# A change to a kernel

A Trainium2 kernel in raw Bass. Each change is traced through the code before it is run; then its result is given, and at the end why.

## The inputs

From the reference program:

~~~python
kernel_name = 'mk_xattn_ffn_d1_seqx_r8_f7d8eb'
~~~

The reference program's inputs, by name, type and shape:

~~~text
x: float32 [32, 56, 128]
ctx_1024: float32 [32, 1500, 128]
mask_BxSxS2_bf1: bool [32, 56, 1500]
L0_xattn_Wk: float32 [128, 128]
L0_xattn_bk: float32 [128]
L0_xattn_Wq: float32 [128, 128]
L0_xattn_bq: float32 [128]
L0_xattn_Wv: float32 [128, 128]
L0_xattn_bv: float32 [128]
L0_xattn_Wo: float32 [128, 128]
L0_xattn_bo: float32 [128]
L0_ffn_gate_w: float32 [128, 8]
L0_ffn_gate_b: float32 [8]
L0_ffn_w1: float32 [8, 128, 512]
L0_ffn_b1: float32 [8, 512]
L0_ffn_w2: float32 [8, 512, 128]
L0_ffn_b2: float32 [8, 128]
~~~

## The kernel

This version passes the check below. Parts that the changes do not touch are left out, as marked.

~~~python
from contextlib import ExitStack
import numpy as np
import concourse.bass as bass
from concourse import mybir
B, S, S2, D = 32, 56, 1500, 128
H, HD = 16, 8
E, FF, TOP_K = 8, 512, 2
CAP = int(1.25 * B * S / E)
FULL, REST, STACK = 2, 32, 4
SLOTS = 128 * FULL + REST
STACKS, RESTS = E // STACK, E // STACK + 1
HIDS = STACK + 1
PAD = 64
PAIRS = B // 2
GP = 2
GROUPS = PAIRS // GP
GT = GP * 2 * PAD
UNITS = 2 * PAIRS
KEYS = S + 1
HP = H // 2
SLAB, SLABS = 32, 4
SH = SLAB // HD
VW = 2 * (HD + 1)
# ... lines 24 to 36 stand in the diff
CHUNKS = [(n, 4) for n in range(0, PAIRS, 4)]
KQ = 4
KCH = 25
N_KCH = S2 // KQ // KCH
WARM_START, WARM_SCATTER, WARM_LANDING = 11, 14, 9
WARM_DRAIN = {16: (4, 5), 17: (6, 5), 18: (4,), 19: (4,), 20: (4,)}
CB_BEFORE, CB_VALID, CB_CAUSAL, CB_BASE, CB_ONE = 128, 256, 384, 384 + S, 384 + S + GP * E
CB = CB_ONE + 128
WQK_LAST, WQK_HEAD, WQK_EXPERT, WQK_TOKEN = 2 * D + 3, 2 * D + 3 + E, 2 * D + 3 + E + SH, 2 * D + 3 + 2 * E + SH
# ... lines 46 to 49 left out
WVO = WVO_BO + D
WG_GATE, WG_CENTRE, WG_BO = D, D + E, 2 * D + E
WG = WG_BO + 1
SCALE = float(1.0 / np.sqrt(np.float32(HD)))
# ... lines 54 to 74 stand in the diff
    if value <= 0:
        return
    eng.wait_ge(sem, value)
def hold(eng, passed):
    eng.sem_inc(passed, 1)
def build(nc, x, x_t, ctx_t, ctx, mask, wqk, wvo, wg, consts_b, w1, b1, w2, b2, out):
    f32, bf16, i32, u8 = mybir.dt.float32, mybir.dt.bfloat16, mybir.dt.int32, mybir.dt.uint8
    ALU, ACT, X = mybir.AluOpType, mybir.ActivationFunctionType, mybir.AxisListType.X
    add, sub, mult = ALU.add, ALU.subtract, ALU.mult
    with ExitStack() as stack:
        def sb(name, shape, dt=f32):
            return stack.enter_context(nc.sbuf_tensor(name, shape, dt))
        def sem(name):
            return stack.enter_context(nc.semaphore(name))
        def dram(name, shape, dt=f32):
            return nc.dram_tensor(name, shape, dt, kind="Internal").ap()
        slots_d = dram("slots_d", (E * SLOTS, REC))
        choice_d = dram("choice_d", (N_DST, D))
        sums_d = dram("sums_d", (KQ * B, D))
        ident = sb("ident", [128, 128])
        warm = sb("warm", [128, 512], bf16)
        cb = sb("cb", [128, CB], bf16)
        ident_b, before, valid = cb[:, 0:128], cb[:, CB_BEFORE:CB_BEFORE + 128], cb[:, CB_VALID:CB_VALID + 128]
        causal, base_row, one_row_b = cb[:, CB_CAUSAL:CB_CAUSAL + S], cb[0:1, CB_BASE:CB_BASE + GP * E], cb[0:1, CB_ONE:CB]
        wqk_s = sb("wqk_s", [128, WQK])
        bk_s, bv_s = wqk_s[:, 2 * D + 1:2 * D + 2], wqk_s[:, 2 * D + 2:2 * D + 3]
        last_slot, head_of = wqk_s[:, WQK_LAST:WQK_LAST + E], wqk_s[:, WQK_HEAD:WQK_HEAD + SH]
        expert_no, token = wqk_s[:, WQK_EXPERT:WQK_EXPERT + E], wqk_s[:, WQK_TOKEN:WQK_TOKEN + PAIRS]
# ... lines 103 to 109 stand in the diff
        wg_s = sb("wg_s", [128, WG])
        gate_c = sb("gate_c", [128, SLAB])
        gate_bo = sb("gate_bo", [128, 1])
        xT = sb("xT", [128, PAIRS * 128])
        gate_xT = sb("gate_xT", [128, 512])
        b1_s = sb("b1_s", [128, E, FC])
        b2_s = sb("b2_s", [128, E, D])
        xs = sb("xs", [128, PAIRS, D])
        x2 = sb("x2", [128, PAIRS, REC])
# ... lines 119 to 124 stand in the diff
        all_gone = sb("all_gone", [1, 1], i32)
        key_sum = sb("key_sum", [128, D])
# ... lines 127 to 133 stand in the diff
        head_keys = [sb(f"head_keys{i}", [128, SH, GT]) for i in range(2)]
        vals = [sb(f"vals{i}", [128, 2 * GP, HP, VW]) for i in range(2)]
        row_max = sb("row_max", [128, GP, H])
        probs = [sb(f"probs{p}", [128, H, PAD]) for p in range(GP)]
# ... lines 138 to 140 left out
        yT = sb("yT", [128, GT])
# ... lines 142 to 149 left out
        earlier = sb("earlier", [128, PAIRS, E], bf16)
# ... lines 151 to 153 left out
        slot_i = sb("slot_i", [128, TOP_K, PAIRS], i32)
# ... lines 155 to 157 left out
        xr = sb("xr", [128, RESTS, REC])
# ... lines 159 to 164 left out
        b2_rest = sb("b2_rest", [128, RESTS, D])
# ... lines 166 to 168 left out
        zeros, empty = sb("zeros", [128, ZC]), sb("empty", [128, ZR, REC])
        chosen = sb("chosen", [128, TOP_K, PAIRS, D])
        keys_c = chosen[:].rearrange("p k n d -> p (k n) d")[:, 0:KCH, :]
        score_p = stack.enter_context(nc.psum_tensor("score_p", [128, SLABS, 512], f32))
        bank = [score_p[:, i, :] for i in range(SLABS)]
        bank += [stack.enter_context(nc.psum_tensor(f"bank{i}", [128, 512], f32)) for i in range(SLABS, 8)]
        named = {b: t[:, :] for b, t in zip("ABCD", bank[4:8])}
        score_v = score_p[:, :, 0:SH * KEYS].rearrange("q i (h k) -> q i h k", k=KEYS)
        x_in = [sem(f"x_in{i}") for i in range(3)]
# ... lines 178 to 197 stand in the diff
        stat2_d, mv2_d, ve2_d, rs2_d = (sem(n) for n in ("stat2_d", "mv2_d", "ve2_d", "rs2_d"))
        logits_d, top_d, top_i_d, onehot_d, ratio_d, weigh_step, weigh_d, taken_d, earlier_d, place, slot_d, token_d, lower_d = (
            sem(n) for n in ("logits_d", "top_d", "top_i_d", "onehot_d", "ratio_d", "weigh_step", "weigh_d", "taken_d", "earlier_d",
                             "place", "slot_d", "token_d", "lower_d"))
        disp_out = sem("disp_out")
        w1_in, w2_in = sem("w1_in"), sem("w2_in")
        xg_in = [sem(f"xg_in{e}") for e in range(E)]
        xgn_d, xrn_d = sem("xgn_d"), sem("xrn_d")
        xgT_d, xgT_ev, up_d, hid_a, hid_v = (sem(n) for n in ("xgT_d", "xgT_ev", "up_d", "hid_a", "hid_v"))
# ... lines 207 to 210 left out
        rest_clear, comb_rest, comb_last = sem("rest_clear"), sem("comb_rest"), sem("comb_last")
# ... lines 212 to 218 left out
        def at(kind, t):
            return named[PLACE[kind, t][0]]
        def wait_filled(eng, kind, t):
            b, i = PLACE[kind, t]
            eng.wait_ge(filled[b], i + 1)
        def wait_emptied(eng, kind, t):
            b, i = PLACE[kind, t]
            eng.wait_ge(emptied[b], i + 1)
        def emptied_by(kind, t):
            return emptied[PLACE[kind, t][0]]
        def tile_in(sems, t):
            return sems[min(t, 2)]
# ... lines 231 to 290 left out
        def _(pool):
            gp = nc.gpsimd
            gp.memset(ident[:], 0.0).then_inc(const_step, 1)
            gp.memset(minus_half[:], -0.5).then_inc(const_step, 1)
            pool.wait_ge(const_step, 2)
            gp.affine_select(out=ident[:], in_=ident[:], compare_op=ALU.not_equal, fill=1.0, base=0,
                             pattern=[[-1, 128]], channel_multiplier=1).then_inc(ident_done, 1)
            gp.memset(minus_one[:], -1.0).then_inc(const_step, 1)
            gp.memset(mean[:], 0.0).then_inc(const_step, 1)
            gp.memset(earlier[:, 0, :], 0.0).then_inc(earlier_d, 1)
            for i in range(2):
# ... lines 302 to 316 stand in the diff
                with pool.If(flag > 0):
                    gp.memset(key_sum[:], 0.0).then_inc(slow_step, 1)
                    quarters = ctx.rearrange("b (w c k) d -> (b w) c k d", w=KQ, k=KCH)
                    with pool.Fori(0, N_KCH) as c:
                        pool.wait_ge(slow_step, c * KCH + 1)
                        pool.dma_start(keys_c, quarters[:, c]).then_inc(slow_dma, 16)
                        pool.wait_ge(slow_dma, c * 16 + 16)
                        hold(pool, passed["pool"])
# ... lines 325 to 343 left out
            def weigh(r):
                first, size = ROUTED[r]
                tiles = slice(first, first + size)
                pool.wait_ge(onehot_d, r + 1)
                pool.wait_ge(ratio_d, first + size)
                gp.tensor_scalar(den[:, tiles], ratio[:, tiles], 1.0, None, add).then_inc(weigh_step, 1)
                pool.wait_ge(weigh_step, 4 * r + 1)
                gp.tensor_tensor(weight[:, 0, tiles], den[:, tiles], minus_one[:, 0:size], ALU.pow).then_inc(weigh_step, 1)
                pool.wait_ge(weigh_step, 4 * r + 2)
                gp.tensor_tensor(weight[:, 1, tiles], weight[:, 0, tiles], ratio[:, tiles], mult).then_inc(weigh_step, 1)
                pool.wait_ge(weigh_step, 4 * r + 3)
                gp.tensor_tensor(shares[:, :, tiles], onehot[:, :, tiles],
                                 weight[:, :, tiles].unsqueeze(3).broadcast_to([128, TOP_K, size, E]), mult).then_inc(weigh_step, 1)
                pool.wait_ge(weigh_step, 4 * r + 4)
                gp.tensor_tensor(x2[:, tiles, WEIGHT:WEIGHT + E], shares[:, 0, tiles], shares[:, 1, tiles], add).then_inc(weigh_d, 1)
            def count(r):
                if r == len(ROUTED) - 1:
                    return
                first, size = ROUTED[r]
                pool.wait_ge(taken_d, r + 1)
# ... lines 364 to 416 stand in the diff
                                      in_offset=None, bounds_check=N_DST - 1, oob_is_err=False).then_inc(sem, 16)
            def send(e, i):
                if e == 0:
                    pool.wait_ge(choices_cleared, 16 * TOP_K)
# ... lines 421 to 436 left out
        def _(act):
            sc = nc.scalar
            act.dma_start(wqk_s[:], wqk).then_inc(wqk_in, 16)
            act.dma_start(m8[:], mask).then_inc(mask_in, 16)
            act.dma_start(cb[:], consts_b).then_inc(consts_in, 16)
            act.dma_start(wvo_s[:], wvo).then_inc(wvo_in, 16)
            act.dma_start(wg_s[:], wg).then_inc(wg_in, 16)
            act.wait_ge(one_done, 1)
            sc.activation(rows_kept[:], one_row[0:1, 0:1], ACT.Exp).then_inc(table_in, 1)
            def empty_queries(t):
                wait_filled(act, "q", t)
# ... lines 448 to 460 stand in the diff
                sc.activation(xnT[t % 2][:], at("norm", t)[:, 0:GT], ACT.Copy).then_inc(emptied_by("norm", t), 1)
            def empty_v(t):
                if t == 0:
                    act.wait_ge(vals_clear, 3)
                wait_filled(act, "v", t)
                if t >= 2:
                    wait_filled(act, "mix", GP * (t - 1) - 1)
                projected = at("v", t)[:, 0:GT].rearrange("k (p h two d) -> k p h two d", p=GP, two=2, d=HD)
                for j in range(2):
                    for to in range(2):
                        last = sc.activation(vals[t % 2][PAD * to:PAD * (to + 1), j:2 * GP:2, :,
                                                         (HD + 1) * to:(HD + 1) * to + HD],
                                             projected[PAD * j:PAD * (j + 1), :, :, to, :], ACT.Copy)
                last.then_inc(emptied_by("v", t), 1)
# ... lines 475 to 480 left out
            def exponential(n):
                if not 0 <= n < PAIRS:
                    return
                for i, half in enumerate(("left", "right")):
                    wait_filled(act, half, n)
                    if n >= 2:
                        wait_filled(act, "mix", n - 2)
                    sc.activation(probsT[n % GP][:, 4 * i:4 * i + 4, :].rearrange("a h q -> a (h q)"), at(half, n), ACT.Exp)\
                        .then_inc(emptied_by(half, n), 1)
            def ratios(n):
                act.wait_ge(top_d, n + 1)
# ... lines 492 to 522 stand in the diff
                    sc.activation(gate_xT[:], at("gate_x", 0), ACT.Identity, bias=gate_bo[:]).then_inc(emptied_by("gate_x", 0), 1)
            act.wait_ge(wb_in, 32)
            act.wait_ge(disp_out, 16 * TOP_K * PAIRS)
            by_expert = slots_d.rearrange("(k c s) r -> k c s r", c=STACK, s=SLOTS)[:, :, 128 * FULL:]
            for k in range(STACKS):
                act.dma_start(xr[:, k], by_expert[k]).then_inc(xr_in, 16)
            act.dma_start(xr[0:REST, STACKS], by_expert[STACKS - 1, STACK - 1]).then_inc(xr_in, 16)
# ... lines 530 to 546 left out
            for c in (1, 3):
                load_upper(act, c)
            for c in (1, 3):
                store(act, c)
# ... lines 551 to 586 stand in the diff
                p = n % GP
# ... lines 588 to 593 stand in the diff
                dve.wait_ge(max_d, n + 1)
                ve.tensor_tensor(probs[p][:].rearrange("q (i h) k -> q i h k", h=SH)[:, :, :, 0:KEYS], score_v,
                                 largest.unsqueeze(3).broadcast_to([128, SLABS, SH, KEYS]), sub).then_inc(sub_d, 1)
            def divide(n):
# ... lines 598 to 600 left out
                wait_filled(dve, "mix", n)
# ... lines 602 to 619 left out
            def choose(n):
# ... lines 621 to 629 left out
                if n in LAST_OF:
                    r = LAST_OF[n]
                    first, size = ROUTED[r]
                    tiles = slice(first, first + size)
# ... lines 634 to 640 left out
            def slots(r):
                first, size = ROUTED[r]
                tiles = slice(first, first + size)
                wait_filled(dve, "rank", r)
                rank = at("rank", r)[:, 0:size * E].rearrange("q (p e) -> q p e", e=E)
                ve.tensor_tensor(over[:, tiles], rank, last_slot.unsqueeze(1).broadcast_to([128, size, E]), ALU.is_gt)\
                    .then_inc(place, 1)
                dve.wait_ge(place, 2 * r + 1)
                ve.scalar_tensor_tensor(slot_e[:, tiles], over[:, tiles], FAR, rank, mult, add).then_inc(emptied_by("rank", r), 1)
                wait_emptied(dve, "rank", r)
                ve.tensor_tensor(slot_k[:, :, tiles], onehot[:, :, tiles],
                                 slot_e[:, tiles].unsqueeze(1).broadcast_to([128, TOP_K, size, E]), mult).then_inc(place, 1)
# ... lines 653 to 664 stand in the diff
                ve.tensor_copy(gate_c[:, 0:E], at("gates", 0)[:, 0:E]).then_inc(emptied_by("gates", 0), 1)
            def gates_folded():
                dve.wait_ge(wvo_in, 16)
                wait_filled(dve, "gate_wo", 0)
                ve.tensor_copy(wvo_s[:, 2 * D:2 * D + E], at("gate_wo", 0)[:, 0:E]).then_inc(emptied_by("gate_wo", 0), 1)
                wait_filled(dve, "gate_bo", 0)
                ve.tensor_copy(gate_bo[:], at("gate_bo", 0)[:, 0:1]).then_inc(gate_bo_d, 1)
                dve.wait_ge(gate_bo_d, 1)
                dve.sem_inc(emptied_by("gate_bo", 0), 1)
# ... lines 674 to 678 left out
                dve.sem_inc(emptied_by("gate_t", 0), 1)
            ve.memset(warm[:], 1.0).then_inc(warm_done, 1)
            ve.memset(one_row[:], 1.0).then_inc(one_done, 1)
            for i in range(2):
                ve.memset(head_keys[i][:].rearrange("p h (b k) -> p h b k", k=PAD)[:, :, :, S], 0.0).then_inc(heads_clear, 1)
            for p in range(GP):
                ve.memset(probs[p][:, :, KEYS:PAD], GONE).then_inc(probs_clear, 1)
            ve.memset(gate_c[:], 0.0).then_inc(gate_clear, 1)
            dve.wait_ge(vals_clear, 2)
            for i in range(2):
                ve.memset(vals[i][0:PAD, :, :, HD], 1.0)
# ... lines 690 to 725 stand in the diff
                    gates_of_x()
                residual(n - 3)
# ... lines 728 to 735 stand in the diff
            def set_rest():
                dve.wait_ge(b2_rest_in, 16 * (E + 1))
                for k in range(RESTS):
                    first = WEIGHT + STACK * min(k, STACKS - 1)
                    ve.tensor_tensor(rest_own[:, k, :], xr[:, k, first:first + STACK], own_expert[:, k, :], mult)\
                        .then_inc(rest_step, 1)
                ve.tensor_tensor(rest_upper[:], xr[:, :, LOWER], row_expert, ALU.is_lt).then_inc(rest_step, 1)
# ... lines 743 to 801 left out
            for c, (n, size) in enumerate(CHUNKS):
                tiles = x2[:, n:n + size, 0:D]
                ve.tensor_tensor(tiles, tiles, chosen[:, 0, n:n + size, :], add).then_inc(lower_add, 1)
            for c, (n, size) in enumerate(CHUNKS):
                dve.wait_ge(upper_in[c], 16)
                dve.wait_ge(lower_add, c + 1)
                tiles = x2[:, n:n + size, 0:D]
                ve.tensor_tensor(tiles, tiles, chosen[:, 1, n:n + size, :], add).then_inc(out_d, 1)
        @block.tensor
        def _(pe):
            mm, tr = nc.tensor.matmul, nc.tensor.transpose
            def take(kind, t):
                b, i = PLACE[kind, t]
                wait(pe, emptied[b], i)
                return named[b]
            def fills(kind, t):
                return filled[PLACE[kind, t][0]]
            def keep_warm(n):
                for _ in range(n):
                    mm(bank[0], warm[:, 0:128], warm[:], start=True, stop=True)
# ... lines 822 to 831 stand in the diff
                last.then_inc(fills("norm", t), 1)
            def project_queries(t):
                if not 0 <= t < GROUPS:
                    return
                wait_emptied(pe, "norm", t)
                mm(take("q", t)[:, 0:GT], wqk_s[:, 0:D], xnT[t % 2][:], start=True, stop=True).then_inc(fills("q", t), 1)
            def project_keys(t):
                if not 0 <= t < GROUPS:
                    return
                pe.wait_ge(tile_in(ctx_in, t), 16)
                mm(take("k", t)[:, 0:2 * GP * S], wqk_s[:, D:2 * D], ctxT[:, 2 * GP * t:2 * GP * (t + 1), 0:S],
                   start=True, stop=True).then_inc(fills("k", t), 1)
            def values(t):
                if not 0 <= t < GROUPS:
# ... lines 846 to 852 stand in the diff
                    last = mm(to[:, D * p:D * (p + 1)], ctxT[:, 2 * n:2 * n + 2].rearrange("c j k -> c (j k)"),
                              wvo_s[:, 0:D], start=True, stop=True)
                last.then_inc(fills("v", t), 1)
            def scores(n):
                if not 0 <= n < PAIRS:
                    return
                t = n // GP
                if n == 0:
                    pe.wait_ge(consts_in, 16)
                    pe.wait_ge(bias_done, 2)
                    pe.wait_ge(heads_clear, 2)
                if n == GP:
                    pe.wait_ge(bias_late, 1)
                    pe.wait_ge(bias_gone, 1)
                wait(pe, sub_d, n)
                for i in range(SLABS):
                    mm(score_v[:, i], ident_b, bias[:, n, 0:KEYS].unsqueeze(1).broadcast_to([128, SH, KEYS]),
                       start=True, stop=False, skip_group_check=True)
# ... lines 871 to 876 stand in the diff
                        lanes = slice(SLAB * i, SLAB * (i + 1))
                        last = mm(score_v[PAD * j:PAD * (j + 1), i], queries[t % 2][lanes, first:first + PAD],
                                  head_keys[t % 2][lanes, :, first:first + KEYS], start=False, stop=True,
                                  skip_group_check=True)
                last.then_inc(score_d, 1)
            def transpose_probs(n):
# ... lines 883 to 888 left out
                for i, half in enumerate(("left", "right")):
                    to = take(half, n)
                    for h in range(4):
                        hp = 4 * i + h
                        last = tr(to[:, 128 * h:128 * (h + 1)], probs[p][:, 2 * hp:2 * hp + 2, :].rearrange("q h k -> q (h k)"),
                                  ident[:])
                    last.then_inc(fills(half, n), 1)
            def mix(n):
# ... lines 897 to 903 left out
                for hp in range(HP):
                    for j in range(2):
                        last = mm(to[PAD * j:PAD * (j + 1), VW * hp:VW * (hp + 1)],
# ... lines 907 to 933 left out
            def gates_centred():
                pe.wait_ge(wg_in, 16)
                mm(take("gates", 0)[:, 0:E], wg_s[:, WG_CENTRE:WG_CENTRE + D], wg_s[:, WG_GATE:WG_GATE + E], start=True, stop=True)\
                    .then_inc(fills("gates", 0), 1)
            def gates_folded():
# ... lines 939 to 941 left out
                for c in range(SLABS):
                    last = mm(to[SLAB * c:SLAB * (c + 1), 0:1], gate_c[:], wg_s[:, WG_BO:WG_BO + 1], start=True, stop=True,
# ... lines 944 to 947 left out
                for c in range(SLABS):
                    last = mm(to[SLAB * c:SLAB * (c + 1), :], gate_c[:], xT[:, 512 * c:512 * (c + 1)], start=True, stop=True,
                              skip_group_check=True)
                last.then_inc(fills("gate_x", 0), 1)
            def gates_of_x():
                wait_emptied(pe, "gate_x", 0)
                to = take("gate_t", 0)
                for i in range(4):
                    last = tr(to[:, 128 * i:128 * (i + 1)], gate_xT[:, 128 * i:128 * (i + 1)], ident[:])
                last.then_inc(fills("gate_t", 0), 1)
            pe.wait_ge(warm_done, 1)
            keep_warm(WARM_START)
            pe.wait_ge(wqk_in, 16)
# ... lines 961 to 993 stand in the diff
                    keep_warm(WARM_DRAIN[n][1])
                if n == 1:
                    gates_folded()
# ... lines 997 to 999 left out
            def transpose_slots(e, i):
# ... lines 1001 to 1004 left out
                for t in range(FULL):
                    last = tr(bank[4 + i][:, 128 * t:128 * (t + 1)], xg[:, e, t, 0:D], ident[:])
                last.then_inc(xgT_d, 1)
            def transpose_rest():
                pe.wait_ge(xrn_d, STACKS)
                for k in range(STACKS):
                    last = tr(bank[6][:, 128 * k:128 * (k + 1)], xr[:, k, 0:D], ident[:])
                last.then_inc(xrT_d, 1)
            def rest(k, experts):
                for f in range(FC):
                    for c, e in enumerate(experts):
                        last = mm(down_rest(k)[REST * c:REST * (c + 1), :], hid[e % HIDS][:, f, 128 * FULL:SLOTS],
# ... lines 1017 to 1066 left out
def kernel(x, ctx_1024, mask_BxSxS2_bf1, L0_xattn_Wk, L0_xattn_bk, L0_xattn_Wq, L0_xattn_bq, L0_xattn_Wv,
# ... lines 1068 to 1108 left out
    for name, a in arrays.items():
        a = np.ascontiguousarray(a)
        feed[f"{name}_in"] = a
        ins.append(nc.dram_tensor(f"{name}_in", a.shape, mybir.dt.from_np(a.dtype), kind="ExternalInput").ap())
# ... lines 1113 to 1116 left out
~~~

## The check

Each version is built for the chip and then run in the instruction-level simulator with its race detector on. The run must end, and the outputs must be finite and agree with the reference within bounds. A version can fail by a data race, a semaphore race, a deadlock, NaN or inf, wrong values, a read of memory that it has not written, or a refusal by the build. The simulator fills memory that was never written with NaN and refuses most reads of bytes that still belong to an earlier tile.

## Change 1, to the kernel above

~~~diff
--- before.py
+++ after.py
@@ -24,13 +24,12 @@
 FC = FF // 128
 WEIGHT, TOKEN, LOWER, MEAN, RSTD = D, D + E, D + E + 1, D + E + 2, D + E + 3
 REC = D + E + 4
-ROUTED = [(n, 2) for n in range(0, PAIRS - 2, 2)] + [(PAIRS - 2, 1), (PAIRS - 1, 1)]
+SINGLE = PAIRS - 4
+ROUTED = [(n, 2) for n in range(0, SINGLE, 2)] + [(n, 1) for n in range(SINGLE, PAIRS)]
+ROUTE_OF = {first + i: r for r, (first, size) in enumerate(ROUTED) for i in range(size)}
 LAST_OF = {first + size - 1: r for r, (first, size) in enumerate(ROUTED)}
-NORMED = [(0, 2), (2, 2), (4, 4), (8, 8)]
-BY_POOL = 4
-ON_VECTOR = 6
 TURNS = PAIRS + 5
-ZR, ZC = 6, 512
+ZR, ZC = 3, 512
 N_DST = TOP_K * PAIRS * 128
 FAR = 8192.0
 GONE = -1.0e30
@@ -54,21 +53,20 @@
 def bank_order():
     uses = {b: [] for b in "ABCD"}
     uses["A"] += [("k", 0)]
-    uses["D"] += [("norm", 0), ("norm", 1)]
-    uses["C"] += [("q", 0), ("gates", 0), ("v", 0)]
-    uses["B"] += [("kept", 0), ("mean", 0), ("gate_wo", 0), ("gate_bo", 0), ("gate_x", 0)]
-    for n in range(TURNS):
+    uses["D"] += [("norm", 0)]
+    uses["C"] += [("q", 0), ("gates", 0)]
+    uses["B"] += [("kept", 0), ("mean", 0), ("v", 0), ("gate_wo", 0), ("gate_bo", 0), ("gate_x", 0)]
+    uses["A"] += [("k", 1), ("norm", 1)]
+    for n in range(1, TURNS):
         g = n // 2
         turn = [("C", "left", n - 1), ("D", "right", n - 1), ("B", "y", n - 2)]
         turn += [("A", "k", g + 1)] if n % 2 == 0 else [("A", "q", g + 1)]
         turn += [("D", "rank", LAST_OF.get(n - 4, -1)), ("C", "mix", n - 1)]
-        turn += [("D", "norm", g + 2)] if n % 2 == 0 else [("A", "v", g + 1)]
-        turn += [("B", "out", n - 2)]
+        turn += [("D", "norm", g + 1)] if n % 2 == 0 else [("A", "v", g + 1)]
+        turn += [("D", "gate_t", 0 if n == 2 else -1), ("B", "out", n - 2)]
         for b, kind, t in turn:
             if 0 <= t < {"k": GROUPS, "q": GROUPS, "v": GROUPS, "norm": GROUPS, "rank": len(ROUTED)}.get(kind, PAIRS):
                 uses[b].append((kind, t))
-        if n == 2:
-            uses["D"].append(("gate_t", 0))
     return {use: (b, i) for b in uses for i, use in enumerate(uses[b])}
 PLACE = bank_order()
 def wait(eng, sem, value):
@@ -103,7 +101,7 @@
         row_expert, own_expert = wqk_s[:, WQK_ROW:WQK_ROW + RESTS], wqk_s[:, WQK_OWN:WQK].rearrange("p (k c) -> p k c", c=STACK)
         bqs = sb("bqs", [128, 1])
         bk_head = sb("bk_head", [128, SH])
-        minus_half, minus_one = sb("minus_half", [128, PAIRS]), sb("minus_one", [128, GP])
+        minus_half, minus_one = sb("minus_half", [128, GP]), sb("minus_one", [128, GP])
         one_row = sb("one_row", [1, 128])
         wvo_s = sb("wvo_s", [128, WVO])
         gate_b, bo_s = wvo_s[:, WVO_GB:WVO_GB + GP * E], wvo_s[:, WVO_BO:WVO]
@@ -119,6 +117,7 @@
         ctxT = sb("ctxT", [128, B, PAD])
         m8 = sb("m8", [128, PAIRS, S], u8)
         mc = sb("mc", [128, PAIRS, S], bf16)
+        mf = sb("mf", [128, PAIRS, S], bf16)
         some = sb("some", [128, PAIRS], bf16)
         bias = sb("bias", [128, PAIRS, PAD], bf16)
         rows_kept = sb("rows_kept", [1, 1])
@@ -127,7 +126,7 @@
         quarter = sb("quarter", [B, KQ, D])
         mean = sb("mean", [B, D])
         stat1, mv1 = sb("stat1", [128, PAIRS, 6]), sb("mv1", [128, PAIRS, 2])
-        ve1, rs1, nb1 = (sb(n, [128, PAIRS]) for n in ("ve1", "rs1", "nb1"))
+        ve1, rs1 = (sb(n, [128, PAIRS]) for n in ("ve1", "rs1"))
         xn = sb("xn", [128, PAIRS, D])
         xnT = [sb(f"xnT{i}", [128, GT]) for i in range(2)]
         queries = [sb(f"queries{i}", [128, GT]) for i in range(2)]
@@ -178,20 +177,21 @@
         ctx_in = [sem(f"ctx_in{i}") for i in range(3)]
         wqk_in, mask_in, wvo_in, wb_in, consts_in, wg_in, xT_in = (
             sem(n) for n in ("wqk_in", "mask_in", "wvo_in", "wb_in", "consts_in", "wg_in", "xT_in"))
-        mean_done, meanT_ev, slow_dma, slow_step = (sem(n) for n in ("mean_done", "meanT_ev", "slow_dma", "slow_step"))
+        mean_done, meanT_ev, meanT_rest, slow_dma, slow_step = (
+            sem(n) for n in ("mean_done", "meanT_ev", "meanT_rest", "slow_dma", "slow_step"))
         slots_cleared, choices_cleared, zeros_done, empties_done = (
             sem(n) for n in ("slots_cleared", "choices_cleared", "zeros_done", "empties_done"))
         passed = {n: sem(f"passed_{n}") for n in ("dve", "pool", "act")}
-        const_step, warm_done, one_done, bias_step, bias_done, bias_late, bias_gone, probs_clear, vals_clear = (
-            sem(n) for n in ("const_step", "warm_done", "one_done", "bias_step", "bias_done", "bias_late", "bias_gone",
+        const_step, warm_done, one_done, mask_d, mf_d, some_d, bias_done, bias_late, bias_gone, probs_clear, vals_clear = (
+            sem(n) for n in ("const_step", "warm_done", "one_done", "mask_d", "mf_d", "some_d", "bias_done", "bias_late", "bias_gone",
                              "probs_clear", "vals_clear"))
         table_in = sem("table_in")
         ident_done, heads_clear, bk_head_done = sem("ident_done"), sem("heads_clear"), sem("bk_head_done")
         flag_step, flag_done, bqs_done = (sem(n) for n in ("flag_step", "flag_done", "bqs_done"))
         gate_clear, gate_c_d, gate_wo_d, gate_bo_d, gate_xT_d, gate_x_d = (
             sem(n) for n in ("gate_clear", "gate_c_d", "gate_wo_d", "gate_bo_d", "gate_xT_d", "gate_x_d"))
-        stat1_d, mv1_d, ve1_d, rs1_d, nb1_d, xn_v, xn_g, xbo_d = (
-            sem(n) for n in ("stat1_d", "mv1_d", "ve1_d", "rs1_d", "nb1_d", "xn_v", "xn_g", "xbo_d"))
+        stat1_d, mv1_d, ve1_d, rs1_d, xn_v, xn_g, xbo_d, keys_v = (
+            sem(n) for n in ("stat1_d", "mv1_d", "ve1_d", "rs1_d", "xn_v", "xn_g", "xbo_d", "keys_v"))
         filled = {b: sem(f"filled_{b}") for b in "ABCD"}
         emptied = {b: sem(f"emptied_{b}") for b in "ABCD"}
         score_d, max_d, sub_d, rden_d = (sem(n) for n in ("score_d", "max_d", "sub_d", "rden_d"))
@@ -302,15 +302,22 @@
                 gp.memset(vals[i][:], 0.0).then_inc(vals_clear, 1)
             gp.memset(zeros[:], 0.0).then_inc(empties_done, 1)
             gp.memset(empty[:], 0.0).then_inc(zeros_done, 1)
-            def power1(i):
-                first, size = NORMED[i]
-                pool.wait_ge(ve1_d, i + 1)
-                gp.tensor_tensor(rs1[:, first:first + size], ve1[:, first:first + size], minus_half[:, 0:size], ALU.pow)\
-                    .then_inc(rs1_d, 1)
-            def normalise(n):
-                i = 2 if n < NORMED[3][0] else 3
-                pool.wait_ge(nb1_d, i - 1)
-                gp.tensor_scalar(xn[:, n, :], xs[:, n, :], rs1[:, n:n + 1], nb1[:, n:n + 1], mult, add).then_inc(xn_g, 1)
+            def keep(tiles):
+                n = tiles.stop - tiles.start
+                gp.tensor_copy(mf[:, tiles, :], m8[:, tiles, :]).then_inc(mf_d, 1)
+                pool.wait_ge(mf_d, 1 if tiles.start == 0 else 2)
+                gp.tensor_tensor(mc[:, tiles, :], mf[:, tiles, :], causal.unsqueeze(1).broadcast_to([128, n, S]), mult)\
+                    .then_inc(mask_d, 1)
+            def power1(t):
+                pairs = slice(GP * t, GP * (t + 1))
+                pool.wait_ge(ve1_d, t + 1)
+                gp.tensor_tensor(rs1[:, pairs], ve1[:, pairs], minus_half[:], ALU.pow).then_inc(rs1_d, 1)
+            def normalise(t):
+                power1(t)
+                pool.wait_ge(rs1_d, t + 1)
+                hold(pool, passed["pool"])
+                for n in range(GP * t, GP * (t + 1)):
+                    gp.tensor_scalar(xn[:, n, :], xs[:, n, :], mv1[:, n, 0:1], rs1[:, n:n + 1], sub, mult).then_inc(xn_g, 1)
             def means():
                 pool.wait_ge(flag_done, 1)
                 flag = pool.value_load(all_gone[0:1, 0:1], min_val=0, max_val=1)
@@ -364,53 +371,51 @@
                 for n in range(first, first + size):
                     pool.wait_ge(earlier_d, n + 1)
                     gp.tensor_tensor(earlier[:, n + 1, :], earlier[:, n, :], taken[:, n, :], add).then_inc(earlier_d, 1)
-            def scatter(r):
-                first, size = ROUTED[r]
+            def scatter(n, k):
+                r = ROUTE_OF[n]
+                if n == 0 and k == 0:
+                    pool.wait_ge(token_d, 1)
+                    pool.wait_ge(slots_cleared, 16)
                 pool.wait_ge(lower_d, r + 1)
-                pool.wait_ge(token_d, 1)
                 pool.wait_ge(weigh_d, r + 1)
                 pool.wait_ge(slot_d, r + 1)
                 hold(pool, passed["pool"])
-                if r == 0:
-                    pool.wait_ge(slots_cleared, 16)
-                for n in range(first, first + size):
-                    for k in range(TOP_K):
-                        gp.indirect_dma_start(
-                            out=slots_d, out_offset=bass.IndirectOffsetOnAxis(ap=slot_i[:, k, n:n + 1], axis=0),
-                            in_=x2[:, n, :], in_offset=None, bounds_check=E * SLOTS - 1,
-                            oob_is_err=False).then_inc(disp_out, 16)
+                gp.indirect_dma_start(
+                    out=slots_d, out_offset=bass.IndirectOffsetOnAxis(ap=slot_i[:, k, n:n + 1], axis=0),
+                    in_=x2[:, n, :], in_offset=None, bounds_check=E * SLOTS - 1, oob_is_err=False).then_inc(disp_out, 16)
             def add_bo(t):
                 gp.tensor_tensor(x2[:, GP * t:GP * (t + 1), 0:D], xs[:, GP * t:GP * (t + 1), :],
                                  bo_s.unsqueeze(1).broadcast_to([128, GP, D]), add).then_inc(xbo_d, 1)
             power1(0)
+            pool.wait_ge(mask_in, 16)
+            pool.wait_ge(consts_in, 16)
+            keep(slice(0, GP))
+            keep(slice(GP, PAIRS))
             pool.wait_ge(zeros_done, 1)
             gp.memset(empty[:, :, TOKEN], FAR).then_inc(empties_done, 1)
-            power1(1)
+            pool.wait_ge(wqk_in, 16)
+            gp.tensor_copy(x2[:, :, TOKEN], token).then_inc(token_d, 1)
             means()
-            power1(2)
-            gp.tensor_copy(x2[:, :, TOKEN], token).then_inc(token_d, 1)
             pool.wait_ge(wvo_in, 16)
-            pool.wait_ge(x_in[2], 16)
-            for n in range(BY_POOL, 2 * BY_POOL):
-                normalise(n)
-            add_bo(0)
-            power1(3)
-            for n in range(2 * BY_POOL, 3 * BY_POOL):
-                normalise(n)
-            add_bo(1)
-            for n in range(3 * BY_POOL, PAIRS):
-                normalise(n)
-            for t in range(2, GROUPS):
-                add_bo(t)
-            for n in range(3, TURNS):
-                if n - 3 < PAIRS:
+            for n in range(TURNS):
+                if 1 <= n + 1 < GROUPS:
+                    normalise(n + 1)
+                if n < GROUPS:
+                    add_bo(n)
+                if 0 <= n - 7 < SINGLE:
+                    wait_emptied(pool, "mix", min(n - 2, PAIRS - 1))
+                    scatter(n - 7, 1)
+                if 0 <= n - 3 < PAIRS:
                     power2(n - 3)
                 if n - 4 in LAST_OF:
-                    r = LAST_OF[n - 4]
-                    weigh(r)
-                    count(r)
-                if n - 5 in LAST_OF:
-                    scatter(LAST_OF[n - 5])
+                    weigh(LAST_OF[n - 4])
+                    count(LAST_OF[n - 4])
+                if 0 <= n - 6 < SINGLE:
+                    pool.wait_ge(max_d, min(n + 1, PAIRS))
+                    scatter(n - 6, 0)
+                if SINGLE <= n - 5 < PAIRS:
+                    for k in range(TOP_K):
+                        scatter(n - 5, k)
             def scatter_results(rows, where, sem):
                 hold(pool, passed["pool"])
                 gp.indirect_dma_start(out=choice_d, out_offset=bass.IndirectOffsetOnAxis(ap=where, axis=0), in_=rows,
@@ -448,13 +453,15 @@
                 wait(act, score_d, GP * (t - 1))
                 sc.activation(queries[t % 2][:], at("q", t)[:, 0:GT], ACT.Identity, bias=bqs[:], scale=SCALE)\
                     .then_inc(emptied_by("q", t), 1)
+            def copy_key(t, h):
+                return sc.activation(head_keys[t % 2][:, h, :].rearrange("p (b k) -> p b k", k=PAD)[:, :, 0:S],
+                                     at("k", t)[:, 0:2 * GP * S].rearrange("p (b k) -> p b k", k=S),
+                                     ACT.Identity, bias=bk_head[:, h:h + 1], scale=head_of[:, h:h + 1])
             def empty_keys(t):
                 wait_filled(act, "k", t)
                 wait(act, score_d, GP * (t - 1))
                 for h in range(SH):
-                    last = sc.activation(head_keys[t % 2][:, h, :].rearrange("p (b k) -> p b k", k=PAD)[:, :, 0:S],
-                                         at("k", t)[:, 0:2 * GP * S].rearrange("p (b k) -> p b k", k=S),
-                                         ACT.Identity, bias=bk_head[:, h:h + 1], scale=head_of[:, h:h + 1])
+                    last = copy_key(t, h)
                 last.then_inc(emptied_by("k", t), 1)
             def empty_norm(t):
                 wait_filled(act, "norm", t)
@@ -492,31 +499,34 @@
                 sc.activation(ratio[:, n:n + 1], top[:, n, 0:1], ACT.Exp, bias=top[:, n, 1:2], scale=-1.0).then_inc(ratio_d, 1)
             act.wait_ge(wqk_in, 16)
             act.wait_ge(bk_head_done, 1)
-            empty_keys(0)
+            wait_filled(act, "k", 0)
+            copy_key(0, 0)
             empty_norm(0)
-            act.wait_ge(bqs_done, 1)
-            empty_queries(0)
-            act.wait_ge(bias_step, 3)
+            copy_key(0, 1).then_inc(emptied_by("k", 0), 1)
+            act.wait_ge(mask_d, 2)
             sc.activation(bias[:, GP:, 0:S], mc[:, GP:, :], ACT.Copy, bias=GONE, scale=-GONE).then_inc(bias_late, 1)
-            empty_norm(1)
-            for n in range(TURNS):
+            empty_keys(1)
+            wait_filled(act, "mean", 0)
+            sc.activation(ctxT[:, 0:4 * GP, S], at("mean", 0)[:, 0:4 * GP], ACT.Copy).then_inc(meanT_ev, 1)
+            for n in range(1, TURNS):
                 g = n // 2
+                if n == 1:
+                    empty_v(0)
                 exponential(n - 1)
                 if 0 <= n - 2 < PAIRS:
                     empty_y(n - 2)
                 if 0 <= n - 4 < PAIRS:
                     ratios(n - 4)
+                if n == 1:
+                    empty_norm(1)
                 if n % 2 == 0:
                     if g + 1 < GROUPS:
                         empty_keys(g + 1)
-                    if g + 2 < GROUPS:
-                        empty_norm(g + 2)
+                        empty_norm(g + 1)
                 else:
                     if g + 1 < GROUPS:
                         empty_queries(g + 1)
                         empty_v(g + 1)
-                if n == 0:
-                    empty_v(0)
                 if n == 1:
                     wait_filled(act, "gate_x", 0)
                     act.wait_ge(gate_bo_d, 1)
@@ -551,36 +561,34 @@
         @block.vector
         def _(dve):
             ve = nc.vector
-            def statistics1(i):
-                first, size = NORMED[i]
-                for t in sorted({min(n // GP, 2) for n in range(first, first + size)}):
-                    dve.wait_ge(x_in[t], 16)
+            def statistics1(t):
+                dve.wait_ge(tile_in(x_in, t), 16)
+                for n in range(GP * t, GP * (t + 1)):
+                    ve.bn_stats(stat1[:, n, :], xs[:, n, :]).then_inc(stat1_d, 1)
+                dve.wait_ge(stat1_d, GP * (t + 1))
                 hold(dve, passed["dve"])
-                for n in range(first, first + size):
-                    ve.bn_stats(stat1[:, n, :], xs[:, n, :]).then_inc(stat1_d, 1)
-                dve.wait_ge(stat1_d, first + size)
+                for n in range(GP * t, GP * (t + 1)):
+                    ve.bn_aggr(mv1[:, n, :], stat1[:, n, :]).then_inc(mv1_d, 1)
+                dve.wait_ge(mv1_d, GP * (t + 1))
+                pairs = slice(GP * t, GP * (t + 1))
+                ve.tensor_scalar(ve1[:, pairs], mv1[:, pairs, 1], 1e-5, None, add).then_inc(ve1_d, 1)
+            def normalise(t):
+                dve.wait_ge(rs1_d, t + 1)
                 hold(dve, passed["dve"])
-                for n in range(first, first + size):
-                    ve.bn_aggr(mv1[:, n, :], stat1[:, n, :]).then_inc(mv1_d, 1)
-                dve.wait_ge(mv1_d, first + size)
-                ve.tensor_scalar(ve1[:, first:first + size], mv1[:, first:first + size, 1], 1e-5, None, add).then_inc(ve1_d, 1)
-            def normalise(i):
-                first, size = NORMED[i]
-                dve.wait_ge(rs1_d, i + 1)
-                hold(dve, passed["dve"])
-                for n in range(first, first + size):
+                for n in range(GP * t, GP * (t + 1)):
                     ve.tensor_scalar(xn[:, n, :], xs[:, n, :], mv1[:, n, 0:1], rs1[:, n:n + 1], sub, mult).then_inc(xn_v, 1)
-            def shift1(i):
-                first, size = NORMED[i]
-                dve.wait_ge(rs1_d, i + 1)
-                ve.scalar_tensor_tensor(nb1[:, first:first + size], mv1[:, first:first + size, 0], -1.0,
-                                        rs1[:, first:first + size], mult, mult).then_inc(nb1_d, 1)
-            def keep(tiles, step):
-                n = tiles.stop - tiles.start
-                ve.tensor_tensor(mc[:, tiles, :], m8[:, tiles, :], causal.unsqueeze(1).broadcast_to([128, n, S]), mult)\
-                    .then_inc(bias_step, 1)
-                dve.wait_ge(bias_step, step + 1)
-                ve.reduce_max(some[:, tiles], mc[:, tiles, :], X).then_inc(bias_step, 1)
+            def copy_key(t, h):
+                return ve.tensor_scalar(head_keys[t % 2][:, h, :].rearrange("p (b k) -> p b k", k=PAD)[:, :, 0:S],
+                                        at("k", t)[:, 0:2 * GP * S].rearrange("p (b k) -> p b k", k=S),
+                                        head_of[:, h:h + 1], bk_head[:, h:h + 1], mult, add)
+            def any_kept(tiles, step):
+                dve.wait_ge(mask_d, step + 1)
+                ve.reduce_max(some[:, tiles], mc[:, tiles, :], X).then_inc(some_d, 1)
+            def flag():
+                wait_filled(dve, "kept", 0)
+                ve.reduce_sum(rows_kept[:], at("kept", 0)[0:1, 0:PAIRS], X).then_inc(emptied_by("kept", 0), 1)
+                wait_emptied(dve, "kept", 0)
+                ve.tensor_scalar(all_gone[:], rows_kept[:], B * S - 0.5, None, ALU.is_lt).then_inc(flag_done, 1)
             def softmax(n):
                 if not 0 <= n < PAIRS:
                     return
@@ -588,6 +596,8 @@
                 largest = row_max[:, p, :].rearrange("q (i h) -> q i h", h=SH)
                 dve.wait_ge(score_d, n + 1)
                 ve.reduce_max(largest, score_v, X).then_inc(max_d, 1)
+                if n == 0:
+                    flag()
                 if n >= 2:
                     wait_filled(dve, "left", n - 2)
                     wait_filled(dve, "right", n - 2)
@@ -653,12 +663,13 @@
                 dve.wait_ge(place, 2 * r + 2)
                 with nc.allow_low_precision(reason="slots are whole numbers, summed in float32"):
                     ve.reduce_sum(slot_i[:, :, tiles], slot_k[:, :, tiles], X).then_inc(slot_d, 1)
-            def mean_column(batches, last):
+            def mean_rest():
+                dve.wait_ge(ctx_in[2], 16)
                 wait_filled(dve, "mean", 0)
-                ve.tensor_copy(ctxT[:, batches, S], at("mean", 0)[:, batches]).then_inc(meanT_ev, 1)
-                if last:
-                    dve.wait_ge(meanT_ev, 2)
-                    dve.sem_inc(emptied_by("mean", 0), 1)
+                ve.tensor_copy(ctxT[:, 4 * GP:, S], at("mean", 0)[:, 4 * GP:B]).then_inc(meanT_rest, 1)
+                dve.wait_ge(meanT_rest, 1)
+                dve.wait_ge(meanT_ev, 1)
+                dve.sem_inc(emptied_by("mean", 0), 1)
             def gates_centred():
                 dve.wait_ge(gate_clear, 1)
                 wait_filled(dve, "gates", 0)
@@ -690,36 +701,30 @@
                 last = ve.memset(vals[i][PAD:128, :, :, VW - 1], 1.0)
             last.then_inc(vals_clear, 1)
             statistics1(0)
+            normalise(0)
             dve.wait_ge(wqk_in, 16)
             ve.tensor_scalar(bk_head[:], head_of, bk_s, None, mult).then_inc(bk_head_done, 1)
             ve.tensor_scalar(bqs[:], wqk_s[:, 2 * D:2 * D + 1], SCALE, None, mult).then_inc(bqs_done, 1)
-            normalise(0)
-            statistics1(1)
-            dve.wait_ge(mask_in, 16)
-            dve.wait_ge(consts_in, 16)
-            keep(slice(0, GP), 0)
+            dve.wait_ge(bk_head_done, 1)
+            wait_filled(dve, "k", 0)
+            hold(dve, passed["dve"])
+            for h in range(2, SH):
+                copy_key(0, h).then_inc(keys_v, 1)
+            any_kept(slice(0, GP), 0)
             ve.tensor_scalar(bias[:, 0:GP, 0:S], mc[:, 0:GP, :], -1.0, -GONE, add, mult).then_inc(bias_done, 1)
-            dve.wait_ge(bias_step, 2)
+            dve.wait_ge(some_d, 1)
             ve.tensor_scalar(bias[:, 0:GP, S], some[:, 0:GP], GONE, None, mult).then_inc(bias_done, 1)
-            normalise(1)
-            keep(slice(GP, PAIRS), 2)
-            dve.wait_ge(bias_step, 4)
+            wait_filled(dve, "q", 0)
+            dve.wait_ge(bqs_done, 1)
+            hold(dve, passed["dve"])
+            ve.tensor_scalar(queries[0][:], at("q", 0)[:, 0:GT], SCALE, bqs[:], mult, add).then_inc(emptied_by("q", 0), 1)
+            any_kept(slice(GP, PAIRS), 1)
+            dve.wait_ge(some_d, 2)
             ve.tensor_scalar(bias[:, GP:, S], some[:, GP:], GONE, None, mult).then_inc(bias_gone, 1)
             softmax(0)
-            wait_filled(dve, "kept", 0)
-            ve.reduce_sum(rows_kept[:], at("kept", 0)[0:1, 0:PAIRS], X).then_inc(emptied_by("kept", 0), 1)
-            wait_emptied(dve, "kept", 0)
-            ve.tensor_scalar(all_gone[:], rows_kept[:], B * S - 0.5, None, ALU.is_lt).then_inc(flag_done, 1)
-            statistics1(2)
             gates_centred()
-            shift1(2)
-            dve.wait_ge(ctx_in[0], 16)
-            dve.wait_ge(ctx_in[1], 16)
-            mean_column(slice(0, 4 * GP), False)
-            dve.wait_ge(ctx_in[2], 16)
-            mean_column(slice(4 * GP, B), True)
-            ve.memset(xr[:, STACKS, :], 0.0).then_inc(rest_clear, 1)
-            ve.memset(b2_rest[:, STACKS, :], 0.0).then_inc(rest_clear, 1)
+            statistics1(1)
+            mean_rest()
             for n in range(1, TURNS):
                 divide(n - 2)
                 if n == 3:
@@ -728,8 +733,11 @@
                 softmax(n)
                 if n == 1:
                     gates_folded()
-                    statistics1(3)
-                    shift1(3)
+                if n + 1 < GROUPS:
+                    statistics1(n + 1)
+                if n == GROUPS:
+                    ve.memset(xr[:, STACKS, :], 0.0).then_inc(rest_clear, 1)
+                    ve.memset(b2_rest[:, STACKS, :], 0.0).then_inc(rest_clear, 1)
                 if n - 4 in LAST_OF:
                     slots(LAST_OF[n - 4])
                 choose(n - 3)
@@ -822,10 +830,10 @@
             def norm(t):
                 if not 0 <= t < GROUPS:
                     return
-                if GP * t < BY_POOL:
-                    pe.wait_ge(xn_v, GP * (t + 1))
+                if t == 0:
+                    pe.wait_ge(xn_v, GP)
                 else:
-                    pe.wait_ge(xn_g, GP * (t + 1) - BY_POOL)
+                    pe.wait_ge(xn_g, GP * t)
                 to = take("norm", t)
                 for p in range(GP):
                     last = tr(to[:, 128 * p:128 * (p + 1)], xn[:, GP * t + p, :], ident[:])
@@ -846,7 +854,7 @@
                     return
                 if t == 0:
                     pe.wait_ge(wvo_in, 16)
-                pe.wait_ge(meanT_ev, 1 if t < 2 else 2)
+                pe.wait_ge(meanT_ev if t < 2 else meanT_rest, 1)
                 to = take("v", t)
                 for p in range(GP):
                     n = GP * t + p
@@ -871,6 +879,8 @@
                 if n % GP == 0:
                     wait_emptied(pe, "k", t)
                     wait_emptied(pe, "q", t)
+                if n == 0:
+                    pe.wait_ge(keys_v, SH // 2)
                 for j in range(2):
                     first = 128 * (n % GP) + PAD * j
                     for i in range(SLABS):
@@ -961,33 +971,36 @@
             project_keys(0)
             pe.wait_ge(ident_done, 1)
             norm(0)
+            keep_warm(1)
             project_queries(0)
+            keep_warm(1)
             scores(0)
-            norm(1)
-            pe.wait_ge(bias_step, 4)
+            pe.wait_ge(some_d, 2)
             mm(take("kept", 0)[0:1, 0:PAIRS], valid[:, 0:1], some[:], start=True, stop=True).then_inc(fills("kept", 0), 1)
-            for n in range(TURNS):
+            project_keys(1)
+            gates_centred()
+            pe.wait_ge(mean_done, 1)
+            tr(take("mean", 0)[:, 0:B], mean[:], ident[0:B, 0:B]).then_inc(fills("mean", 0), 1)
+            for n in range(1, TURNS):
                 g = n // 2
-                if n:
-                    scores(n)
+                scores(n)
+                if n == 1:
+                    values(0)
                 transpose_probs(n - 1)
                 turn_y(n - 2)
+                if n == 1:
+                    norm(1)
                 if n % 2 == 0:
                     project_keys(g + 1)
                 else:
                     project_queries(g + 1)
-                if n == 0:
-                    gates_centred()
-                    pe.wait_ge(mean_done, 1)
-                    tr(take("mean", 0)[:, 0:B], mean[:], ident[0:B, 0:B]).then_inc(fills("mean", 0), 1)
-                    values(0)
                 if n in WARM_DRAIN:
                     keep_warm(WARM_DRAIN[n][0])
                 if n - 4 in LAST_OF:
                     ranks(LAST_OF[n - 4])
                 mix(n - 1)
                 if n % 2 == 0:
-                    norm(g + 2)
+                    norm(g + 1)
                 else:
                     values(g + 1)
                 if n in WARM_DRAIN and len(WARM_DRAIN[n]) > 1:
~~~

### Trace

1. The diff in order.
- Constants: `ROUTED` becomes six doubles and four singles, `ROUTE_OF` is new, `ZR` goes 6 to 3, and `NORMED`, `BY_POOL`, `ON_VECTOR` go.
- `bank_order`: norm 1 and k 1 move to bank A, v 0 to bank B, and gate_t into the turn list.
- Buffers: `mf` is added, `nb1` goes, `minus_half` shrinks. Semaphores `mask_d`, `mf_d`, `some_d`, `keys_v`, `meanT_rest` are new.
- Pool: `keep`, `power1(t)`, `normalise(t)`, and `scatter(n, k)` spread over turns.
- Scalar: `copy_key`, the mean column for 8 batches, a loop from 1.
- Vector: `statistics1(t)`, `copy_key` for h 2 and 3, `any_kept`, `flag`, `mean_rest`, q 0, and a later `rest_clear`.
- Tensor: norm and values waits, the `keys_v` wait, reordered start.

2. Does PE fill each bank in the listed order?
- A lists k0, k1, norm1, q1, v1, k2. PE issues `project_keys(0)`, `project_keys(1)`, then in turn 1 `norm(1)`, `project_queries(1)`, `values(1)`, and in turn 2 `project_keys(2)`.
- B lists kept, mean, v0, gate_wo, gate_bo, gate_x, y0. PE issues kept, mean, `values(0)`, then `gates_folded()`.
- C lists q0, gates, left0, mix0, left1, and PE agrees.
- D lists norm0, right0, right1, norm2, gate_t. PE runs `norm(g + 1)` at n=2; the `gates_of_x` call is in left-out lines. The printed orders match.

3. Can `emptied` be met by the wrong increment? B receives kept (vector, 1), mean (vector, 2), v0 (scalar, 3), gate_wo (vector, 4). Each later fill waits for the preceding count through `take`, so no two empties of one bank are outstanding. A is emptied by scalar throughout: k0, k1, norm1, q1, v1. C receives q0 and gates from vector, then left0 from scalar, each behind a fill. The counts are single-valued.

4. k0 has two readers. Scalar copies h=0 and 1 and increments `emptied` A; vector copies h=2 and 3 with `keys_v`. Could `project_keys(1)` overwrite A while vector reads? Its `take` waits only for scalar's 1. PE earlier passes `pe.wait_ge(keys_v, SH // 2)` in `scores(0)`, with SH=4 and so 2. That line closes the overwrite. `head_keys[0]` is next written by `empty_keys(2)`, after `score_d` >= 2, which follows `keys_v`.

5. Do the two readers themselves collide? Both wait only for k0 filled and may read bank A together. The same holds for mean: scalar reads columns 0:8 of B and vector 8:32. The Trainium skill's PSUM page says that on the chip even two reads from different engines in one bank and quadrant raise `PSUM_COLLISION`. The data itself is only read, and no write is unordered with it. Whether the simulator's detector reports read against read is not shown by the printed code; this is a residual risk and not a data fault.

6. Mean column. Scalar writes `ctxT[:, 0:8, S]` without `ctx_in` waits. It has waited for filled k0 and k1, whose matmuls waited for `ctx_in[0]` and `ctx_in[1]`, covering batches 0:4 and 4:8. Vector waits for `ctx_in[2]` before writing 8:32. `values(t)` waits `meanT_ev` for t<2 and `meanT_rest` after, so each reader has its writer. Vector waits for both copies before the increment of `emptied` B.

7. Start-up deadlock?
- Vector finishes `statistics1(0)`, pool `power1(0)` gives `rs1_d` 1, and vector normalises 2 pairs (`xn_v` 2). PE does norm0, scalar empties it after key 0, PE projects q0.
- Pool `keep` uses `mf_d` 1 then 2 and gives `mask_d` 1, 2. Vector takes `some_d` 1, both `bias_done`, q0, then `some_d` 2. PE `scores(0)` needs none of the later ones.
- Then `kept` lets `flag()` run inside `softmax(0)`, giving `flag_done`; pool `means()` releases the transpose. Scalar and vector copy it, and `values(0)` follows.
- `sub_d` 1 comes after `flag()`, which PE feeds before `scores(1)`. No cycle.

8. Normalising. Pool trip n=0 handles t=1, needing `ve1_d` 2; vector runs `statistics1(1)` before its loop. Trip n=1 needs 3, produced in vector turn 1. The last is t=7 at n=6, from vector turn 6. PE `norm(t)` waits `xn_g` 2t: 2 for t=1, 14 for t=7. Pool produces exactly 14. `add_bo(n)` follows a `ve1_d` wait reached after `x_in`; for n=7 group 7's wait has passed. `rs1` and `mv1` scalars are behind `rs1_d` and `mv1_d`.

9. Scatter turns. Pair 0 goes at n=6 (k=0) and n=7 (k=1); pair 11 at 17 and 18; pairs 12 to 15 at 17 to 20 with both k. That is 32 scatters, matching `16 * TOP_K * PAIRS`. For pair 0 r=0, whose slots come in vector turn 5; for pair 12 r=6, slots in turn 16, before pool turn 17. The added `max_d` n+1 wait needs `softmax(n)` in vector turn n, ahead of that turn's later work, and the mix wait needs `divide(n-2)`, the first act of vector turn n. Neither shown producer needs a later pool step. Token and clear waits occur in the first scatter and hold for later ones in pool's program order.

10. Remaining places. `xnT[0]` is rewritten at t=2 after filled norm 2, and PE matmuls complete in order, so q0 has read it. `bias[:, GP:]` is guarded by `bias_late` and `bias_gone`. Vector's q0 reads `bqs` after `bqs_done`. The two added `keep_warm(1)` calls write `bank[0]` before `scores(0)` restarts it. Pool operands are all SBUF, and `mf` is written before the multiply. `empty` loses 1680 bytes and `mf` adds 1792, so space barely moves. The DMA that uses `ZR` is left out; 18 rows per partition divide by 3 as by 6. `rest_clear` at turn 8 precedes the last scatter; its waiters are left out.

11. No printed wait is unmet and no write is unordered. The riskiest new access is vector's read of k0 in bank A beside `project_keys(1)`, closed by `pe.wait_ge(keys_v, SH // 2)`. The shared reads of A and B remain the main doubt, as a bank conflict. The forecast is a pass, with B as the alternative.

Verdict before the run: it passes the check (chance of passing: 66 in 100).

### Result

The version failed with a data race.

~~~text
PsumBankConflict: PSUM bank conflict (core 0): DVE READ(bank4) and the earlier Activation READ(bank4) both use PSUM bank 4, partitions 0-31, and nothing orders them: the earlier instruction is Activation instruction #7 and engine DVE is only synchronized with Activation instructions through #0.
Prior Instruction I-838 : ACT Activation wait:S[filled_A]>=1 out=[dt.float32@head_keys0_set:[[1024, 128], [64, 4], [1, 56]]] in=[dt.float32@bank4_set:[[512, 128], [1, 224]], dt.float32@bk_head_set:[[4, 128], [1, 1]], dt.float32@wqk_s_set+267:[[310, 128], [1, 1]], 0] func=ActivationFunctionType.Identity 
Current Instruction I-1237 : DVE TensorScalarPtr out=[dt.float32@head_keys0_set+512:[[1024, 128], [64, 4], [1, 56]]] in=[dt.float32@bank4_set:[[512, 128], [1, 224]], dt.float32@wqk_s_set+269:[[310, 128], [1, 1]], dt.float32@bk_head_set+2:[[4, 128], [1, 1]]] op0=AluOpType.mult reverse0=False op1=AluOpType.add reverse1=False apply_transpose=False is_tensor_scalar_addr=False is_scalar_tensor_tensor=False is_tensor_tensor_scan=False negate_second_output=False  update:S[keys_v]++1
~~~

## Trying a fix

Step 5 found this fault. The earlier I-838 is scalar's `copy_key(0, 0)`; the current I-1237 is vector's h=2 copy, offset 512. Both read bank4, `bank[4]`, letter A, partitions 0-31 named. The mean readers of bank B need the same order.

~~~diff
--- before.py
+++ after.py
@@ -667,7 +667,7 @@
                 dve.wait_ge(ctx_in[2], 16)
                 wait_filled(dve, "mean", 0)
+                dve.wait_ge(meanT_ev, 1)
                 ve.tensor_copy(ctxT[:, 4 * GP:, S], at("mean", 0)[:, 4 * GP:B]).then_inc(meanT_rest, 1)
                 dve.wait_ge(meanT_rest, 1)
-                dve.wait_ge(meanT_ev, 1)
                 dve.sem_inc(emptied_by("mean", 0), 1)
             def gates_centred():
@@ -708,4 +708,5 @@
             dve.wait_ge(bk_head_done, 1)
             wait_filled(dve, "k", 0)
+            wait_emptied(dve, "k", 0)
             hold(dve, passed["dve"])
             for h in range(2, SH):
~~~

Vector now reads k0 after scalar's last copy and the mean after scalar's `meanT_ev`; `keys_v` still holds back `project_keys(1)`. The new k0 wait needs norm0, fed by vector's earlier `normalise(0)`; the mean wait needs k1 and the mean, both fed before it, so no cycle appears. No count or space changes. The chief risk is a second fault hidden by this early stop, in the moved banks, scatter turns or left-out lines. Chance of passing: 77 in 100.

The patched version passed the check.

The run confirms the new order in the simulator; the patched version was not run on a chip. Both hunks cure rather than quiet: each puts scalar's reads before vector's. Vector still copies h=2 and 3, but gives up overlap with scalar's k0 reads and, through their place in scalar's order, with `empty_norm(0)`; the two mean copies no longer overlap. No run tested the mean hunk alone. The printed lines show no further place to mend.

## Why change 1 failed

The deciding rule is the one that step 5 takes from the Trainium skill's PSUM page: two engines may not use one bank and quadrant unordered, reads against reads included. A chip can be harmed: that page measures status 1004 and wrong data for colliding reads. This kernel on a chip was not run.

Before the change k0 and the mean each had one reading engine: scalar's `empty_keys(0)` for k0 and vector's `mean_column` for the mean.

The trace in hindsight. Step 5 went wrong in its judgement. It found the exact pair and cited the page's rule, then set it aside as "a residual risk and not a data fault" because nothing is written. The printed check does not name a bank conflict, but the run reports it as a data race. Step 11's "No printed wait is unmet and no write is unordered" repeats the same narrowing to writes. Step 1 is also wrong that k 1 moves to bank A: the old list already put `("A", "k", g + 1)` there in turn 0. Only norm 1 moves to A, and this slip did not cause the failure.

Step 4 is right that `pe.wait_ge(keys_v, SH // 2)` protects against `project_keys(1)`, but that orders the tensor engine, not the two readers.

Step 5's second place is also real by that rule, though the message does not report it: `dve.wait_ge(meanT_ev, 1)` stood after the vector copy. The patched version moves that wait ahead of the copy, so it no longer has this fault. What step 6 says of `ctxT` and of the increment of `emptied` B is true, but it does not order the two reads of bank B.

To carry over. When a change splits the emptying of one PSUM bank between the Scalar and Vector engines, look for an order, direct or through other waits, from one reader to the other. Where both touch the same 32-partition quadrant, a shared wait on the fill alone leaves a bank conflict even if both only read.
